# A change to a kernel

A Trainium2 kernel in raw Bass. Each change is traced through the code before it is run; then its result is given, and at the end why.

## The inputs

From the reference program:

~~~python
kernel_name = 'mk_prb_d2_jaxref_r8_0b889a'
~~~

The reference program's inputs, by name, type and shape:

~~~text
L0_attn_x: float32 [4, 512, 256]
L0_attn_Wz: float32 [256, 256]
L0_attn_bz: float32 [256]
L0_attn_Wn: float32 [256, 256]
L0_attn_bn: float32 [256]
L0_ffn_router_w: float32 [8, 256]
L0_ffn_gate_w: float32 [8, 256, 176]
L0_ffn_up_w: float32 [8, 256, 176]
L0_ffn_down_w: float32 [8, 176, 256]
L0_ffn_s_gate_w: float32 [256, 352]
L0_ffn_s_gate_b: float32 [352]
L0_ffn_s_up_w: float32 [256, 352]
L0_ffn_s_up_b: float32 [352]
L0_ffn_s_down_w: float32 [352, 256]
L0_ffn_s_down_b: float32 [256]
L1_attn_W_DKV_w: float32 [64, 256]
L1_attn_W_DKV_b: float32 [64]
L1_attn_W_UK_w: float32 [2048, 64]
L1_attn_W_UK_b: float32 [2048]
L1_attn_W_UV_w: float32 [2048, 64]
L1_attn_W_UV_b: float32 [2048]
L1_attn_W_KR_w: float32 [64, 128]
L1_attn_W_KR_b: float32 [64]
L1_attn_W_DQ_w: float32 [192, 256]
L1_attn_W_DQ_b: float32 [192]
L1_attn_W_UQ_w: float32 [2048, 192]
L1_attn_W_UQ_b: float32 [2048]
L1_attn_W_QR_w: float32 [64, 128]
L1_attn_W_QR_b: float32 [64]
L1_attn_W_O_w: float32 [256, 2048]
L1_attn_W_O_b: float32 [256]
L1_ffn_w_router: float32 [8, 256]
L1_ffn_wg: float32 [8, 640, 256]
L1_ffn_wu: float32 [8, 640, 256]
L1_ffn_wd: float32 [8, 256, 640]
L1_ffn_sg: float32 [2, 640, 256]
L1_ffn_su: float32 [2, 640, 256]
L1_ffn_sd: float32 [2, 256, 640]
~~~

## The kernel

This version passes the check below. Parts that the changes do not touch are left out, as marked.

~~~python
from contextlib import ExitStack
import concourse.bass as bass
from concourse import mybir
F32 = mybir.dt.float32
F32R = mybir.dt.float32r
I32 = mybir.dt.int32
U32 = mybir.dt.uint32
ALU = mybir.AluOpType
ACT = mybir.ActivationFunctionType
AX = mybir.AxisListType
P = 128
BATCH, SEQ, DIM = 4, 512, 256
TOKENS = BATCH * SEQ
NT = TOKENS // P
TPC = SEQ // P
KD = DIM // P
E = 8
TOPK = 2
MAX_TILES = (TOPK * TOKENS + E * (P - 1)) // P
SLOTS = MAX_TILES * P
EPS = 1e-5
PAIRS = NT // 2
# ... lines 23 to 28 left out
NSH = 2
def split_passes(a, b):
    return [(a[0], b[0]), (a[1], b[0]), (a[0], b[1])]
class Ctx:
    kept, phase = [], []
    def __init__(self, nc, stack):
        self.nc, self.stack = nc, stack
    def sb(self, name, shape, dt=F32):
        t = self.stack.enter_context(self.nc.sbuf_tensor(name, shape, dt))
        return t
    def sem(self, name):
        keep = name.startswith(("out_stored", "scattered", "gathered", "weights_in"))
        s = self.nc.alloc_semaphore(name=name)
        (self.kept if keep else self.phase).append(s)
        return s
def chain(engine, sem):
    count = [0]
    def link(ins):
        count[0] += 1
        ins.then_inc(sem, 1)
        engine.wait_ge(sem, count[0])
    return link
# ... lines 51 to 128 left out
def norm_route_scalar(act, G, n, ps, softmax):
# ... lines 130 to 135 left out
    if softmax:
        act.wait_ge(n.rmax_ready, 1)
        act.activation(n.rexp[:, :, :], n.probs[:, :, :], ACT.Exp).then_inc(n.score_ready, 1)
    else:
        act.wait_ge(n.rmax_ready, 1)
        act.activation(n.rexp[:, :, :], n.probs[:, :, :], ACT.Exp, scale=-1.0).then_inc(n.score_ready, 1)
def norm_route_vector(dve, G, n, ps, x, x_landed, softmax):
# ... lines 143 to 147 left out
    for t in range(NT):
        if x_landed is not None and t % TPC == 0:
            dve.wait_ge(x_landed[t // TPC], 16)
        dve.bn_stats(n.stats[:, t, :], x[:, t, :]).then_inc(n.stat_done, 1)
# ... lines 152 to 172 left out
    def each(a):
        return a.unsqueeze(2).to_broadcast(wide)
    if softmax:
# ... lines 176 to 182 left out
        link(dve.tensor_tensor(n.probs[:, :, :], n.rexp[:, :, :], each(n.rmax[:, :]), ALU.mult))
    else:
        dve.wait_ge(n.logits_done, 1)
        dve.tensor_scalar(n.probs[:, :, :], ps[:, 4, 0:P].rearrange("p (t e) -> p t e", e=E), -88.0, None, ALU.max
# ... lines 187 to 234 left out
def scatter_gpsimd(pool, G, n, sorted_x):
    for r in range(TOPK):
        pool.wait_ge(n.slots_ready, r + 1)
        for t in range(NT):
            pool.wait_ge(n.xn_ready, t + 1)
            pool.indirect_dma_start(sorted_x[:, :], bass.IndirectOffsetOnAxis(ap=G.slot[:, r, t:t + 1], axis=0),
                                    n.xn[:, t, :], None).then_inc(n.scattered, 16)
class Routed:
    def __init__(self, c, L, hidden, rows, banks):
        self.L, self.I, self.rows, self.n = L, hidden, rows, hidden // rows
# ... lines 245 to 269 left out
    def step(t, load):
        if load:
            row = sp.snap(P * t + P)
            sp.wait_ge(R.x_tr, t + 1)
            sp.dma_start(R.xg[:, :], sorted_x[bass.ds(row, P), :]).then_inc(R.x_in, 16)
        row = sp.snap(P * t - P)
        sp.wait_ge(R.y_up, t)
        sp.dma_start(sorted_y[bass.ds(row, P), :], R.y[:, :]).then_inc(R.y_stored, 16)
# ... lines 278 to 284 left out
def rtensor(pe, G, R, W, ps, eid_ready, weights_landed):
    wide, down0 = 2 * R.I, KD * 2 * R.I
    def x_transposes(value):
        pe.wait_ge(R.x_in, 16 * value)
        for k in range(KD):
            last = pe.transpose(ps[:, 4, k * P:(k + 1) * P], R.xg[:, k * P:(k + 1) * P], G.ident[:, :])
        last.then_inc(R.x_tr, 1)
    def gate_up(t, value):
        e = pe.value_load(G.eid[0:1, bass.ds(t, 1)], min_val=0, max_val=E - 1)
        at = pe.snap(e * R.stride)
        if weights_landed is not None:
            ready = pe.snap(16 * e + 16)
            pe.wait_ge(weights_landed, ready)
# ... lines 298 to 304 left out
    def down(t, value, before):
        e = pe.value_load(G.eid[0:1, bass.ds(t, 1)], min_val=0, max_val=E - 1)
        at = pe.snap(e * R.stride)
        pe.wait_ge(R.h_up, value)
        if before is not None:
            pe.wait_ge(R.y_up, before)
        for c in range(R.n):
            last = pe.matmul(ps[:, 7, 0:DIM], R.hT[:, c * P:(c + 1) * P],
                             W[0:R.rows, bass.ds(at + (down0 + c * DIM), DIM)], start=(c == 0), stop=(c == R.n - 1))
        last.then_inc(R.dn_done, 1)
    def h_transposes(value):
        pe.wait_ge(R.h_done, value)
        for c in range(R.n):
            last = pe.transpose(ps[0:R.rows, 5 + c // 4, (c % 4) * P:(c % 4) * P + P],
                                R.h[:, c * R.rows:(c + 1) * R.rows], G.ident[:, :])
        last.then_inc(R.h_tr, 1)
# ... lines 321 to 338 left out
def rscalar(act, R, ps):
    gw = R.banks // 2 if R.banks > 1 else 1
    def x_up(value):
        act.wait_ge(R.x_tr, value)
        act.activation(R.xT[:, :], ps[:, 4, 0:DIM], ACT.Copy).then_inc(R.x_up, 1)
    def silu(value):
        act.wait_ge(R.gu_done, value)
        src = ps[:, 0, 0:R.I] if R.banks == 1 else ps[:, 0:gw, 0:R.width]
        dst = R.silu[:, :] if R.banks == 1 else R.silu[:, :].rearrange("p (b w) -> p b w", b=gw)
        act.activation(dst, src, ACT.Silu).then_inc(R.silu_done, 1)
    def y_up(value, stored):
        act.wait_ge(R.dn_done, value)
        if stored is not None:
            act.wait_ge(R.y_stored, stored)
        act.activation(R.y[:, :], ps[:, 7, 0:DIM], ACT.Copy).then_inc(R.y_up, 1)
# ... lines 354 to 366 left out
def rvector(dve, R, ps):
    gw = R.banks // 2 if R.banks > 1 else 1
    def h(value):
        dve.wait_ge(R.silu_done, value)
        up = ps[:, 0, R.I:2 * R.I] if R.banks == 1 else ps[:, gw:2 * gw, 0:R.width]
        dst, s = (R.h[:, :], R.silu[:, :]) if R.banks == 1 else (
            R.h[:, :].rearrange("p (b w) -> p b w", b=gw), R.silu[:, :].rearrange("p (b w) -> p b w", b=gw))
        dve.tensor_tensor(dst, up, s, ALU.mult).then_inc(R.h_done, 1)
    def h_up(value):
        dve.wait_ge(R.h_tr, value)
        n = min(R.n, 4)
        if R.n > 4:
            dve.tensor_copy(R.hT[:, 4 * P:R.n * P], ps[0:R.rows, 6, 0:(R.n - 4) * P])
        dve.tensor_copy(R.hT[:, 0:n * P], ps[0:R.rows, 5, 0:n * P]).then_inc(R.h_up, 1)
# ... lines 381 to 385 left out
def gather_gpsimd(pool, G, R, sorted_y, first, second, gathered):
    pool.wait_ge(R.y_stored, 16 * MAX_TILES)
    for t in range(NT):
        for r, dst in enumerate((first, second)):
            pool.indirect_dma_start(dst[:, t, :], None, sorted_y[:, :],
                                    bass.IndirectOffsetOnAxis(ap=G.slot[:, r, t:t + 1], axis=0)
                                    ).then_inc(gathered[t // TPC], 16)
def combine_vector(dve, G, acc, first, second, gathered, summed):
    for t in range(NT):
        dve.wait_ge(gathered[t // TPC], 16 * TOPK * TPC)
        dve.scalar_tensor_tensor(out=acc[:, t, :], in0=first[:, t, :], scalar=G.weight[:, 0, t:t + 1],
                                 in1=acc[:, t, :], op0=ALU.mult, op1=ALU.add).then_inc(summed, 1)
        dve.wait_ge(summed, 2 * t + 1)
        dve.scalar_tensor_tensor(out=acc[:, t, :], in0=second[:, t, :], scalar=G.weight[:, 1, t:t + 1],
                                 in1=acc[:, t, :], op0=ALU.mult, op1=ALU.add).then_inc(summed, 1)
class LoopChain:
    def __init__(self, engine, sem, i, per):
        self.engine, self.sem, self.i, self.per, self.k = engine, sem, i, per, 0
    def __call__(self, ins):
        self.k += 1
        ins.then_inc(self.sem, 1)
        self.engine.wait_ge(self.sem, self.per * self.i + self.k)
    def close(self):
        assert self.k == self.per
def split_gpsimd(pool, raw, hi, lo, landed, steps, count):
    if landed is not None:
        pool.wait_ge(landed, 16)
    pool.tensor_copy(hi, raw).then_inc(steps, 1)
    pool.wait_ge(steps, count + 1)
    pool.tensor_tensor(lo, raw, hi, ALU.subtract).then_inc(steps, 1)
    return count + 2
# ... lines 417 to 455 left out
def layer0(nc, G, ps, A, sorted_x, sorted_y, x_dram):
    with ExitStack() as stack:
        c = Ctx(nc, stack)
        n = NormRoute(c, 0)
        R = Routed(c, 0, I0, C0, 1)
        x = c.sb("x", [P, NT, DIM])
        W = c.sb("experts0", [P, E * R.stride])
# ... lines 463 to 484 left out
        GATE, UP = [6, 4, 6], [7, 5, 7]
# ... lines 486 to 488 left out
        CHUNK = TPC * DIM
# ... lines 490 to 508 left out
            def _(pool):
                k = split_gpsimd(pool, gw[:, :, :], gw_hi[:, :, :], gw_lo[:, :, :], gw_in, wsplit, 0)
                k = split_gpsimd(pool, su[:, :, :], su_hi[:, :, :], su_lo[:, :, :], su_in, wsplit, k)
                k = split_gpsimd(pool, sd[:, :, :], sd_hi[:, :, :], sd_lo[:, :, :], sd_in, wsplit, k)
                k = split_gpsimd(pool, db[:, :], db_hi[:, :], db_lo[:, :], db_in, wsplit, k)
                pool.wait_ge(zeroed, 16)
                scatter_gpsimd(pool, G, n, sorted_x)
                gather_gpsimd(pool, G, R, sorted_y, n.xn, x, gathered)
# ... lines 517 to 578 left out
                    def silu(ci):
                        rows = S0[ci]
                        act.wait_ge(gate_done, 3 * i + (ci + 1))
                        act.activation(hf[0:rows, ci, :], ps[0:rows, GATE[ci], :], ACT.Silu,
                                       bias=sb[0:rows, ci:ci + 1]).then_inc(silu_done, 1)
                    def round_h(ci):
                        rows = S0[ci]
                        act.wait_ge(hf_done, 3 * i + (ci + 1))
                        act.activation(hs_hi[0:rows, ci, :], hf[0:rows, ci, :], ACT.Copy).then_inc(hhi_done, 1)
# ... lines 588 to 605 left out
                    def gru(e):
                        dve.wait_ge(gates_done, 6 * i + (5 + e))
                        link(dve.scalar_tensor_tensor(out=s[:, e, :], in0=ps[:, KD + e, :], scalar=gb05[:, e:e + 1],
                                                      in1=s[:, e, :], op0=ALU.add, op1=ALU.max))
                        link(dve.tensor_tensor(z[:, e, :], z[:, e, :], s[:, e, :], ALU.mult))
                        dve.tensor_tensor_scan(h[:, e, :], keep[:, e, :], z[:, e, :], 0.5, ALU.mult,
                                               ALU.add).then_inc(gru_h, 1)
                    def shared(ci):
                        rows = S0[ci]
                        dve.wait_ge(up_done, 3 * i + (ci + 1))
                        dve.wait_ge(silu_done, 3 * i + (ci + 1))
                        dve.scalar_tensor_tensor(out=hf[0:rows, ci, :], in0=ps[0:rows, UP[ci], :],
                                                 scalar=sb[0:rows, 3 + ci:4 + ci], in1=hf[0:rows, ci, :],
                                                 op0=ALU.add, op1=ALU.mult).then_inc(hf_done, 1)
                    def rest(ci):
                        rows = S0[ci]
                        dve.wait_ge(hhi_done, 3 * i + (ci + 1))
                        dve.tensor_tensor(hs_lo[0:rows, ci, :], hf[0:rows, ci, :], hs_hi[0:rows, ci, :],
                                          ALU.subtract).then_inc(hs_split, 1)
# ... lines 625 to 642 left out
def layer1_shared(nc, G, ps, A, sorted_x):
    with ExitStack() as stack:
        c = Ctx(nc, stack)
        n = NormRoute(c, 1)
        NC = I1 // C1
# ... lines 648 to 659 left out
            def _(sp):
                sp.dma_start(n.rw[:, :, :], A["L1_router"]).then_inc(n.rw_landed, 16)
                sp.dma_start(raw[:, :], A["s1"][:, 0, :]).then_inc(raw_in, 16)
                sp.wait_ge(wsplit, 2)
                sp.dma_start(raw[:, :], A["s1"][:, 1, :]).then_inc(raw_in, 16)
            @block.gpsimd
            def _(pool):
                split_gpsimd(pool, raw[:, :], w_hi[:, :], w_lo[:, :], raw_in, wsplit, 0)
                scatter_gpsimd(pool, G, n, sorted_x)
                pool.wait_ge(n.scattered, 16 * TOPK * NT)
            def down(pe, i, ci):
                if ci == 0:
                    pe.wait_ge(acc_free, i + 1)
                pe.wait_ge(hs_split, NC * i + (ci + 1))
                for t in range(TPC):
                    h2 = [a[:, ci, t * P:(t + 1) * P] for a in (hs_hi, hs_lo)]
                    w2 = [w[:, down0 + ci * DIM:down0 + (ci + 1) * DIM] for w in (w_hi, w_lo)]
                    for q, (a, b) in enumerate(split_passes(h2, w2)):
                        last = pe.matmul(ps[:, 4 + t, 0:DIM], a, b, start=(ci == 0 and q == 0),
                                         stop=(ci == NC - 1 and q == 2))
                return last
# ... lines 681 to 713 left out
                        def silu(ci):
                            act.wait_ge(gate_done, NC * i + (ci + 1))
                            if ci >= 2:
                                act.wait_ge(hs_split, NC * i + (ci - 1))
                            act.activation(hf[:, ci % 2, :], ps[:, 2 * (ci % 2), :], ACT.Silu).then_inc(silu_done, 1)
                        def round_h(ci):
                            act.wait_ge(hf_done, NC * i + (ci + 3))
                            act.activation(hs_hi[:, ci, :], hf[:, ci % 2, :], ACT.Copy).then_inc(hhi_done, 1)
# ... lines 722 to 741 left out
                        def product(ci):
                            dve.wait_ge(up_done, NC * i + (ci + 1))
                            dve.wait_ge(silu_done, NC * i + (ci + 1))
                            dve.tensor_tensor(hf[:, ci % 2, :], ps[:, 2 * (ci % 2) + 1, :], hf[:, ci % 2, :], ALU.mult
                                              ).then_inc(hf_done, 1)
                        def rest(ci):
                            dve.wait_ge(hhi_done, NC * i + (ci + 1))
                            dve.tensor_tensor(hs_lo[:, ci, :], hf[:, ci % 2, :], hs_hi[:, ci, :], ALU.subtract
                                              ).then_inc(hs_split, 1)
# ... lines 751 to 758 left out
def layer1_routed(nc, G, ps, A, sorted_x, sorted_y, W):
    with ExitStack() as stack:
        c = Ctx(nc, stack)
        R = Routed(c, 1, I1, C1, 4)
# ... lines 763 to 765 left out
            def _(sp):
                rsync(sp, R, sorted_x, sorted_y, (ready, 1))
            @block.gpsimd
            def _(pool):
                pool.sem_inc(ready, 1)
                for e in range(E):
                    pool.dma_start(W[:, e * R.stride:(e + 1) * R.stride],
                                   A["e1"][:, e * R.stride:(e + 1) * R.stride]).then_inc(weights_in, 16)
                    pool.wait_ge(weights_in, 16 * (e + 1))
            @block.tensor
            def _(pe):
                rtensor(pe, G, R, W, ps, ready, weights_in)
            @block.scalar
            def _(act):
                rscalar(act, R, ps)
            @block.vector
            def _(dve):
                rvector(dve, R, ps)
HEADS, HD = 16, 128
QC, KVC = 192, 64
QR = [96, 97]
HP = HEADS // 2
HALF = 2
SCALE = float(HD) ** -0.5
def attention(nc, G, ps, A, sorted_y, out_dram, stored):
    with ExitStack() as stack:
# ... lines 792 to 794 left out
        M = c.sb("M", [P, HP, DIM])
# ... lines 796 to 819 left out
def absorb(nc, c, G, ps, A, N_hi, N_lo, U_hi, U_lo, M, obias, onesrow, dq_hi, dq_lo, dk_hi, dk_lo, dq_b, dk_b,
# ... lines 821 to 824 left out
    GH = 4
    with nc.Block() as block:
        @block.sync
        def _(sp):
            sp.dma_start(uq[:, :, :], A["uq"]).then_inc(q_in, 16)
            sp.dma_start(uk[:, :, :], A["uk"]).then_inc(k_in, 16)
            sp.dma_start(uv[:, :, :], A["uv"]).then_inc(v_in, 16)
            sp.dma_start(wo[:, :, :], A["wo"]).then_inc(o_in, 16)
            sp.dma_start(dq[:, :, :], A["dq"]).then_inc(d_in, 16)
            sp.dma_start(dk[:, :, :], A["dk"]).then_inc(d_in, 16)
            sp.dma_start(dq_b[:, :], A["dq_b"]).then_inc(b_in, 16)
            sp.dma_start(dk_b[:, :], A["dk_b"]).then_inc(b_in, 16)
            sp.dma_start(uv_b[:, :], A["uv_b"]).then_inc(b_in, 16)
            sp.dma_start(o_b[:, :], A["o_b"]).then_inc(b_in, 16)
            sp.wait_ge(b_in, 64)
        @block.gpsimd
        def _(pool):
            pool.memset(onesrow[:, :], 1.0)
            pool.wait_ge(d_in, 32)
            pool.tensor_copy(dq_hi[:, :, :], dq[:, :, :]).then_inc(dhi, 1)
            pool.tensor_copy(dk_hi[:, :, :], dk[:, :, :]).then_inc(dhi, 1)
            pool.wait_ge(dhi, 2)
            pool.tensor_tensor(dq_lo[:, :, :], dq[:, :, :], dq_hi[:, :, :], ALU.subtract).then_inc(dsplit, 1)
            pool.tensor_tensor(dk_lo[:, :, :], dk[:, :, :], dk_hi[:, :, :], ALU.subtract).then_inc(dsplit, 1)
            pool.wait_ge(dsplit, 2)
        @block.tensor
        def _(pe):
# ... lines 852 to 861 left out
            pe.wait_ge(v_in, 32)
            for p in range(HP):
                if p >= 2:
                    pe.wait_ge(m_up, 2 * (p - 1))
# ... lines 866 to 876 left out
        def _(act):
            for g in range(HEADS // GH):
                for ch in range(2):
                    act.wait_ge(n_mm, 2 * g + ch + 1)
                    src = ps[0:QR[ch], 2 * (g % 2) + ch, 0:GH * (KVC + 1)].rearrange("p (h c) -> p h c", h=GH)
                    dst = N_hi[0:QR[ch], ch, :].rearrange("p (h c) -> p h c", c=KVC)[:, GH * g:GH * (g + 1), :]
                    act.activation(dst, src[:, :, 0:KVC], ACT.Copy).then_inc(n_hi, 1)
                    act.activation(U_hi[0:QR[ch], ch, GH * g:GH * (g + 1)], src[:, :, KVC], ACT.Copy).then_inc(n_hi, 1)
        @block.vector
        def _(dve):
            for g in range(HEADS // GH):
                for ch in range(2):
# ... lines 889 to 894 left out
                    dve.tensor_tensor(lo, src[:, :, 0:KVC], hi, ALU.subtract).then_inc(n_lo, 1)
            for p in range(HP):
                dve.wait_ge(m_mm, p + 1)
                for r in range(2):
# ... lines 899 to 912 left out
        def span(b):
            return slice(b * SEQ, (b + 1) * SEQ)
# ... lines 915 to 964 left out
                        act.wait_ge(cq_mm, 2 * b + 2)
                        for m in range(2):
                            act.activation(cq[0][0:QR[0], m, span(b)], ps[0:QR[0], bank + m, :], ACT.Identity,
                                           bias=dq_b[:, m:m + 1]).then_inc(cq_hi, 1)
                    if b >= 1:
                        a, bank = b - 1, 4 * ((b - 1) % 2)
                        act.wait_ge(tr_mm, 2 * a + 1)
                        act.activation(vall[:, 0, a * TPC:(a + 1) * TPC, :],
                                       ps[:, bank + 3, :].rearrange("p (t c) -> p t c", t=TPC)[:, :, 0:KVC], ACT.Copy
                                       ).then_inc(vall_hi, 1)
            @block.vector
            def _(dve):
                for b in range(BATCH + 1):
                    if b < BATCH:
                        bank = 4 * (b % 2)
                        dve.wait_ge(ckv_hi, b + 1)
                        dve.scalar_tensor_tensor(out=ckv[1][:, span(b)], in0=ps[:, bank + 2, :], scalar=dk_b[:, 0:1],
                                                 in1=ckv[0][:, span(b)], op0=ALU.add, op1=ALU.subtract
                                                 ).then_inc(ckv_lo, 1)
                        for m in range(2):
                            dve.wait_ge(cq_hi, 2 * b + (m + 1))
                            dve.scalar_tensor_tensor(out=cq[1][0:QR[0], m, span(b)], in0=ps[0:QR[0], bank + m, :],
                                                     scalar=dq_b[:, m:m + 1], in1=cq[0][0:QR[0], m, span(b)],
                                                     op0=ALU.add, op1=ALU.subtract).then_inc(cq_lo, 1)
                    if b >= 1:
                        a, bank = b - 1, 4 * ((b - 1) % 2)
                        dve.wait_ge(tr_mm, 2 * a + 2)
                        dve.tensor_copy(vall[:, 1, a * TPC:(a + 1) * TPC, :],
                                        ps[:, bank + 2, :].rearrange("p (t c) -> p t c", t=TPC)[:, :, 0:KVC]
                                        ).then_inc(vall_lo, 1)
                        dve.wait_ge(qb_mm, b)
                        dve.tensor_copy(qb[:, a * TPC:(a + 1) * TPC, :],
                                        ps[:, bank, 0:TPC * HEADS].rearrange("p (t h) -> p t h", t=TPC)
                                        ).then_inc(qb_up, 1)
            @block.gpsimd
            def _(pool):
                for i, (part, value) in enumerate(((v1[:, :, KVC:P], 1.0), (v0[:, :, KVC:P], 0.0))):
                    pool.memset(part.bitcast(F32), value).then_inc(ones_set, 1)
                    pool.wait_ge(ones_set, i + 1)
                pool.wait_ge(ob_up, 1)
                for b in range(BATCH):
                    pool.wait_ge(cq_mm, 2 * b + 2)
                    for part in range(2):
                        pool.memset(cq[part][QR[0]:QR[1], 1, span(b)].bitcast(F32), 1.0 - part).then_inc(ones_set, 1)
                        pool.wait_ge(ones_set, 2 * b + (part + 3))
                    tiles = G.acc[:, b * TPC:(b + 1) * TPC, :]
                    pool.tensor_tensor(tiles, tiles, obias_all[:, :].unsqueeze(1).to_broadcast([P, TPC, DIM]), ALU.add
                                       ).then_inc(ob_add, 1)
                    pool.wait_ge(ob_add, b + 1)
def attend(nc, c, G, ps, sorted_y, out_dram, stored, N, M, cq, ckv, vall, v1, v0, qb):
    ckc = [c.sb(f"ckc_{s}", [P, SEQ], F32R) for s in ("hi", "lo")]
    qs = c.sb("qs", [P, 4, SEQ], F32R)
    mx, full, shift = c.sb("mx", [P, TPC]), c.sb("full", [P, TPC]), c.sb("shift", [P, 2, TPC])
    diag = c.sb("diag", [P, 2, TPC, P], F32R)
    pf = c.sb("pf", [P, 2, HALF * SEQ])
    p_hi, p_lo = c.sb("p_hi", [P, 2, HALF * SEQ], F32R), c.sb("p_lo", [P, 2, HALF * SEQ], F32R)
    num, den = c.sb("num", [P, 2, SEQ]), c.sb("den", [P, 2, SEQ])
    O = c.sb("O", [P, HP, SEQ])
    index, wfix = c.sb("index", [P, TOPK, TPC], U32), c.sb("wfix", [P, TOPK, TPC])
    rows = c.sb("rows", [P, TOPK, TPC, DIM])
    (ckc_hi, ckc_lo, v1_up, v0_up, qp_mm, q_hi, q_lo, mx_mm, mx_done, full_done, shift_done, diag_done, st_mm,
     exps, lo_a, lo_b, pv_mm, drained, inverted, normed, op_mm, oadd, fixed, gathered, summed) = (
         c.sem(f"{s}_at") for s in (
             "ckc_hi", "ckc_lo", "v1_up", "v0_up", "qp_mm", "q_hi", "q_lo", "mx_mm", "mx_done", "full_done",
             "shift_done", "diag_done", "st_mm", "exps", "lo_a", "lo_b", "pv_mm", "drained", "inverted", "normed",
             "op_mm", "oadd", "fixed", "gathered", "summed"))
    QB, PVB = 6, 7
    LEAD = 4
    HC = SEQ // 2
    ROUTED = TOPK * TPC
    def heads(b, h):
        return HEADS * b + h
    def sequences(engine, step, tail):
        for s in range(LEAD):
            step(0, s, False)
        with engine.Fori(0, BATCH - 1) as b:
            for s in range(LEAD, HEADS + LEAD):
                step(b, s, False)
        for s in range(LEAD, HEADS + 1):
            step(BATCH - 1, s, True)
        tail(BATCH - 1)
    def begins(b):
        return isinstance(b, int) and b == 0
    def normalised(s):
        return ((s - 3) // 2, 0) if s % 2 else ((s - 4) // 2, 1)
    def nothing(b):
        pass
    with nc.Block() as block:
        @block.sync
        def _(sp):
            for b in range(BATCH):
                sp.wait_ge(oadd, 2 * b + 2)
                sp.dma_start(out_dram.rearrange("(t p) d -> p t d", p=P)[:, b * TPC:(b + 1) * TPC, :],
                             G.acc[:, b * TPC:(b + 1) * TPC, :]).then_inc(stored, 16)
            sp.wait_ge(stored, 16 * BATCH)
        @block.gpsimd
        def _(pool):
            def make_diag(b, h):
                pool.wait_ge(shift_done, heads(b, h + 1))
                pool.tensor_tensor(diag[:, h % 2, :, :], G.ident[:, :].unsqueeze(1).to_broadcast([P, TPC, P]),
                                   shift[:, h % 2, :].unsqueeze(2).to_broadcast([P, TPC, P]), ALU.mult
                                   ).then_inc(diag_done, 1)
            def normalise(b, s):
                p, half = normalised(s)
                pool.wait_ge(inverted, 2 * HP * b + (2 * p + half + 1))
                cols = slice(half * HC, (half + 1) * HC)
                pool.tensor_tensor(O[:, p % HP, cols], num[:, p % 2, cols], den[:, p % 2, cols], ALU.mult
                                   ).then_inc(normed, 1)
            def step(b, s, last):
                k = s % HEADS
                if k == 0 and s < HEADS or s == HEADS and not last:
                    here = b + s // HEADS
                    if s == HEADS:
                        pool.wait_ge(summed, ROUTED * b + ROUTED)
                    pool.tensor_copy(index[:, :, :], G.slot[:, :, bass.ds(TPC * here, TPC)]).then_inc(fixed, 1)
                    pool.tensor_copy(wfix[:, :, :], G.weight[:, :, bass.ds(TPC * here, TPC)]).then_inc(fixed, 1)
                    pool.wait_ge(fixed, 2 * here + 2)
                if not (last and s + 1 >= HEADS):
                    make_diag(b, s + 1)
                if k < ROUTED and not (last and s >= HEADS):
                    r, j = k % TOPK, k // TOPK
                    pool.indirect_dma_start(rows[:, r, j, :], None, sorted_y[:, :],
                                            bass.IndirectOffsetOnAxis(ap=index[:, r, j:j + 1], axis=0)
                                            ).then_inc(gathered, 16)
                if s == HEADS + 3:
                    pool.wait_ge(op_mm, 2 * b + 1)
                if s >= 3:
                    normalise(b, s)
                if not (last and s >= HEADS):
                    pool.wait_ge(exps, 4 * HEADS * b + (4 * s + 4))
                    for i in range(2):
                        cols = slice(i * SEQ, (i + 1) * SEQ)
                        pool.tensor_tensor(p_lo[:, 1, cols], pf[:, 1, cols], p_hi[:, 1, cols], ALU.subtract
                                           ).then_inc(lo_b, 1)
                if s == HEADS + 3:
                    pool.wait_ge(op_mm, 2 * b + 2)
            def tail(b):
                normalise(b, HEADS + 1)
                normalise(b, HEADS + 2)
            make_diag(0, 0)
            sequences(pool, step, tail)
        @block.tensor
        def _(pe):
            def q_proj(b, p, first=False):
                if not first:
                    pe.wait_ge(q_lo, heads(b, 2 * p))
                    if p == HP + 3:
                        pe.wait_ge(oadd, 2 * b + 2)
                here = b + p // HP
                for ch in range(2):
                    at = 2 * (p % HP) * KVC
                    n2 = [w[0:QR[ch], ch, at:at + 2 * KVC] for w in N]
                    c2 = [w[0:QR[ch], ch, bass.ds(SEQ * here, SEQ)] for w in cq]
                    for q, (u, v) in enumerate(split_passes(n2, c2)):
                        done = pe.matmul(ps[:, QB, :], u, v, start=(ch == 0 and q == 0), stop=(ch == 1 and q == 2))
                done.then_inc(qp_mm, 1)
            def maxima(b, h, half, first=False):
                if half == 0:
                    pe.wait_ge(q_lo, heads(b, h + 1))
                if not first:
                    pe.wait_ge(mx_done, 2 * HEADS * b + (2 * h + half))
                for i in range(2):
                    t = 2 * half + i
                    done = pe.matmul(ps[:, i, :], qs[:, h % 4, t * P:(t + 1) * P],
                                     ckv[0][:, bass.ds(SEQ * (b + h // HEADS), SEQ)], start=True, stop=True)
                done.then_inc(mx_mm, 1)
            def scores(b, h, half, first=False):
                if half == 0:
                    pe.wait_ge(diag_done, heads(b, h + 1))
                    if h % HEADS == 0:
                        pe.wait_ge(ckc_hi, b + (h // HEADS + 1))
                        pe.wait_ge(ckc_lo, b + (h // HEADS + 1))
                if not first:
                    pe.wait_ge(exps, 4 * HEADS * b + (4 * (h - 1) + 2 * half + 2))
                for i in range(HALF):
                    t, out = HALF * half + i, ps[:, 2 + 2 * half + i, :]
                    pe.matmul(out, ckc[0][:, t * P:(t + 1) * P], qs[:, h % 4, :], start=True, stop=False)
                    pe.matmul(out, ckc[1][:, t * P:(t + 1) * P], qs[:, h % 4, :], start=False, stop=False)
                    done = pe.matmul(out, G.ones[:, :], diag[:, h % 2, :, :].rearrange("p t c -> p (t c)"),
                                     start=False, stop=True)
                done.then_inc(st_mm, 1)
            def values(b, h, half, first=False):
                if half == 0:
                    if not first:
                        pe.wait_ge(drained, 2 * HEADS * b + 2 * h)
                    if h % HEADS == 0:
                        pe.wait_ge(v1_up, b + (h // HEADS + 1))
                        pe.wait_ge(v0_up, b + (h // HEADS + 1))
                    pe.wait_ge(lo_a, heads(b, h + 1))
                for i in range(HALF):
                    if half == 1:
                        pe.wait_ge(lo_b, 2 * HEADS * b + (2 * h + i + 1))
                    t, cols = HALF * half + i, slice(i * SEQ, (i + 1) * SEQ)
                    for q, (u, v) in enumerate(((v1, p_hi), (v1, p_lo), (v0, p_hi))):
                        done = pe.matmul(ps[:, PVB, :], u[:, t, :], v[:, half, cols],
                                         start=(t == 0 and q == 0), stop=(t == TPC - 1 and q == 2))
                if half == 1:
                    done.then_inc(pv_mm, 1)
            def output(b, half, last=False):
                pe.wait_ge(normed, 2 * HP * b + (2 * (HP - 1) + half + 1))
                pe.wait_ge(q_lo, heads(b, HEADS) if last else heads(b, HEADS + 4))
                if half == 1:
                    pe.wait_ge(oadd, 2 * b + 1)
                for i in range(2):
                    t = 2 * half + i
                    for p in range(HP):
                        done = pe.matmul(ps[:, QB, i * DIM:(i + 1) * DIM], O[:, p, t * P:(t + 1) * P], M[:, p, :],
                                         start=(p == 0), stop=(p == HP - 1))
                done.then_inc(op_mm, 1)
            def step(b, s, last):
                here, more, first = not (last and s >= HEADS), not (last and s + 1 >= HEADS), begins(b) and s == 0
                if more:
                    maxima(b, s + 1, 0)
                if not first:
                    values(b, s - 1, 0, begins(b) and s == 1)
                if here:
                    scores(b, s, 0, first)
                if more:
                    maxima(b, s + 1, 1)
                if not first:
                    values(b, s - 1, 1)
                if s == HEADS + 3:
                    output(b, 1)
                if here:
                    scores(b, s, 1, first)
                if s == HEADS + 2:
                    output(b, 0)
                if s % 2 == 1 and not (last and (s + 3) // 2 >= HP):
                    q_proj(b, (s + 3) // 2)
            def tail(b):
                output(b, 0, True)
                output(b, 1, True)
            q_proj(0, 0, True)
            q_proj(0, 1)
            maxima(0, 0, 0, True)
            maxima(0, 0, 1)
            sequences(pe, step, tail)
        @block.scalar
        def _(act):
            def q_up(b, p):
                act.wait_ge(qp_mm, HP * b + (p + 1))
                for r in range(2):
                    act.activation(qs[0:KVC, (2 * p + r) % 4, :], ps[r * KVC:(r + 1) * KVC, QB, :],
                                   ACT.Copy).then_inc(q_hi, 1)
            def fix_keys(here):
                act.activation(ckc[0][:, :], ckv[0][:, bass.ds(SEQ * here, SEQ)].bitcast(F32), ACT.Copy
                               ).then_inc(ckc_hi, 1)
            def fix_values(here):
                act.activation(v1[:, :, 0:KVC], vall[:, 0, bass.ds(TPC * here, TPC), :].bitcast(F32), ACT.Copy
                               ).then_inc(v1_up, 1)
            def exponentials(b, s, half):
                src = ps[:, 2 + 2 * half:4 + 2 * half, :].rearrange("p b c -> p (b c)")
                if not (begins(b) and s == 0):
                    if half == 0:
                        act.wait_ge(lo_a, heads(b, s))
                    else:
                        act.wait_ge(lo_b, 2 * HEADS * b + 2 * s)
                act.activation(pf[:, half, :], src, ACT.Exp, scale=SCALE).then_inc(exps, 1)
                act.activation(p_hi[:, half, :], src, ACT.Exp, scale=SCALE).then_inc(exps, 1)
            def drain(b, h):
                p, at = h // 2, (h % 2) * KVC
                act.wait_ge(pv_mm, heads(b, h + 1))
                if h % 2 == 0 and not (begins(b) and p < 2):
                    act.wait_ge(normed, 2 * HP * b + 2 * (p - 1))
                act.activation(num[at:at + KVC, p % 2, :], ps[0:KVC, PVB, :], ACT.Copy).then_inc(drained, 1)
                act.activation(den[at:at + KVC, p % 2, :], ps[KVC:P, PVB, :], ACT.Copy).then_inc(drained, 1)
            def step(b, s, last):
                here = not (last and s >= HEADS)
                if here:
                    act.wait_ge(st_mm, 2 * HEADS * b + (2 * s + 1))
                    exponentials(b, s, 0)
                if not (begins(b) and s == 0):
                    drain(b, s - 1)
                if s == HEADS and not last:
                    fix_values(b + 1)
                if here:
                    act.wait_ge(st_mm, 2 * HEADS * b + (2 * s + 2))
                    if s == HEADS - 1 and not last:
                        fix_keys(b + 1)
                    exponentials(b, s, 1)
                if s % 2 == 1 and not (last and (s + 3) // 2 >= HP):
                    q_up(b, (s + 3) // 2)
            q_up(0, 0)
            q_up(0, 1)
            fix_keys(0)
            fix_values(0)
            sequences(act, step, nothing)
        @block.vector
        def _(dve):
            def q_rest(b, p):
                for r in range(2):
                    h = 2 * p + r
                    dve.wait_ge(q_hi, heads(b, h + 1))
                    dve.tensor_tensor(qs[KVC:P, h % 4, :], ps[r * KVC:(r + 1) * KVC, QB, :],
                                      qs[0:KVC, h % 4, :], ALU.subtract).then_inc(q_lo, 1)
            def fix_keys(here):
                dve.tensor_copy(ckc[1][:, :], ckv[1][:, bass.ds(SEQ * here, SEQ)]).then_inc(ckc_lo, 1)
            def fix_values(here):
                dve.tensor_copy(v0[:, :, 0:KVC], vall[:, 1, bass.ds(TPC * here, TPC), :]).then_inc(v0_up, 1)
            def row_max(b, h, half):
                dve.wait_ge(mx_mm, 2 * HEADS * b + (2 * h + half + 1))
                dve.tensor_reduce(mx[:, 2 * half:2 * half + 2], ps[:, 0:2, :], AX.X, ALU.max).then_inc(mx_done, 1)
            def row_shift(b, h):
                bias = qb[:, bass.ds(TPC * (b + h // HEADS), TPC), h % HEADS]
                dve.wait_ge(mx_done, 2 * HEADS * b + (2 * h + 2))
                dve.tensor_tensor(full[:, :], mx[:, :], bias, ALU.add).then_inc(full_done, 1)
                dve.wait_ge(full_done, heads(b, h + 1))
                dve.tensor_tensor(shift[:, h % 2, :], bias, full[:, :], ALU.subtract).then_inc(shift_done, 1)
            def invert(b, s):
                p, half = normalised(s)
                dve.wait_ge(drained, 2 * HEADS * b + 4 * (p + 1))
                part = den[:, p % 2, half * HC:(half + 1) * HC]
                dve.reciprocal(part, part).then_inc(inverted, 1)
            def add_output(b, half):
                dve.wait_ge(op_mm, 2 * b + (half + 1))
                dve.wait_ge(summed, ROUTED * b + ROUTED)
                tiles = G.acc[:, bass.ds(TPC * b + 2 * half, 2), :].rearrange("p t d -> p (t d)")
                dve.tensor_tensor(tiles, ps[:, QB, :], tiles, ALU.add).then_inc(oadd, 1)
            def add_routed(b, k):
                r, j = k % TOPK, k // TOPK
                tile = G.acc[:, bass.ds(TPC * b + j, 1), :].rearrange("p a d -> p (a d)")
                dve.wait_ge(gathered, 16 * ROUTED * b + 16 * ROUTED)
                if r > 0:
                    dve.wait_ge(summed, ROUTED * b + k)
                dve.scalar_tensor_tensor(out=tile, in0=rows[:, r, j, :], scalar=wfix[:, r, j:j + 1], in1=tile,
                                         op0=ALU.mult, op1=ALU.add).then_inc(summed, 1)
            def step(b, s, last):
                here, more = not (last and s >= HEADS), not (last and s + 1 >= HEADS)
                if more:
                    row_max(b, s + 1, 0)
                if s == HEADS + 3:
                    add_output(b, 0)
                if s >= 3:
                    invert(b, s)
                if more:
                    row_max(b, s + 1, 1)
                    row_shift(b, s + 1)
                if s == HEADS and not last:
                    dve.wait_ge(pv_mm, heads(b, HEADS))
                    fix_values(b + 1)
                if here:
                    dve.wait_ge(exps, 4 * HEADS * b + (4 * s + 2))
                    dve.tensor_tensor(p_lo[:, 0, :], pf[:, 0, :], p_hi[:, 0, :], ALU.subtract).then_inc(lo_a, 1)
                if s == HEADS - 1 and not last:
                    dve.wait_ge(st_mm, 2 * HEADS * b + 2 * HEADS)
                    fix_keys(b + 1)
                if s == HEADS + 3:
                    add_output(b, 1)
                if s % 2 == 1 and not (last and (s + 3) // 2 >= HP):
                    q_rest(b, (s + 3) // 2)
                if ROUTED <= s < 2 * ROUTED:
                    add_routed(b, s - ROUTED)
            def tail(b):
                invert(b, HEADS + 1)
                invert(b, HEADS + 2)
                add_output(b, 0)
                add_output(b, 1)
            q_rest(0, 0)
            q_rest(0, 1)
            fix_keys(0)
            fix_values(0)
            row_max(0, 0, 0)
            row_max(0, 0, 1)
            row_shift(0, 0)
            sequences(dve, step, tail)
def program(nc, A, x_dram, out_dram):
    sorted_x = nc.dram_tensor("sorted_x", (SLOTS, DIM), F32, kind="Internal").ap()
    sorted_y = nc.dram_tensor("sorted_y", (SLOTS, DIM), F32, kind="Internal").ap()
    class G:
        pass
    with ExitStack() as stack:
        Ctx.kept, Ctx.phase = [], []
        c = Ctx(nc, stack)
        ps = stack.enter_context(nc.psum_tensor("ps", [P, 8, 512], F32))
        stored = c.sem("out_stored")
        G.acc = c.sb("acc", [P, NT, DIM])
        G.xT_hi = c.sb("xT_hi", [P, KD, TOKENS], F32R)
        G.xT_lo = c.sb("xT_lo", [P, KD, TOKENS], F32R)
        make_constants(nc, c, G)
        layer0(nc, G, ps, A, sorted_x, sorted_y, x_dram)
        layer1_shared(nc, G, ps, A, sorted_x)
        stride1 = KD * 2 * I1 + (I1 // C1) * DIM
        with nc.sbuf_tensor("experts1", [P, E * stride1], F32) as W:
            layer1_routed(nc, G, ps, A, sorted_x, sorted_y, W)
        nc.clear_and_free_semaphores(Ctx.phase)
        nc.all_engine_barrier()
        attention(nc, G, ps, A, sorted_y, out_dram, stored)
def kernel(**inputs):
    import numpy as np
    import concourse.bacc as bacc
    from concourse.bass_utils import run_bass_kernel_spmd
    a = {k: np.asarray(v) for k, v in inputs.items()}
    def rows(w, p=P):
        return w.reshape(-1, p, w.shape[-1]).transpose(1, 0, 2)
    def cols(v):
        out = np.zeros((-(-v.size // P), P), v.dtype)
        out.reshape(-1)[:v.size] = v
        return out.T
    def padded(w):
        out = np.zeros((-(-w.shape[0] // P) * P, w.shape[1]), w.dtype)
        out[:w.shape[0]] = w
        return rows(out)
    def experts(gate, up, down, p):
        gu = np.concatenate([gate, up], 2)
        ne = gu.shape[0]
        gu = gu.reshape(ne, KD, P, -1).transpose(2, 0, 1, 3).reshape(P, ne, -1)
        d = down.reshape(ne, -1, p, DIM).transpose(2, 0, 1, 3).reshape(p, ne, -1)
        dp = np.zeros((P,) + d.shape[1:], d.dtype)
        dp[:p] = d
        return np.concatenate([gu, dp], 2).reshape(P, -1)
    host = {
        "L0_router": rows(a["L0_ffn_router_w"].T),
        "gru_w": rows(np.concatenate([a["L0_attn_Wz"].T, a["L0_attn_Wn"].T], 1)),
        "gru_b": np.concatenate([cols(a["L0_attn_bz"]), cols(a["L0_attn_bn"])], 1),
        "s0_gu": rows(np.concatenate([a["L0_ffn_s_gate_w"], a["L0_ffn_s_up_w"]], 1)),
        "s0_d": padded(a["L0_ffn_s_down_w"]),
        "s0_b": np.concatenate([cols(a["L0_ffn_s_gate_b"]), cols(a["L0_ffn_s_up_b"])], 1),
        "s0_db": a["L0_ffn_s_down_b"].reshape(1, DIM),
        "e0": experts(a["L0_ffn_gate_w"], a["L0_ffn_up_w"], a["L0_ffn_down_w"], C0),
    }
    bias_column = lambda w, b, n: np.concatenate([w.reshape(HEADS, HD, n), b.reshape(HEADS, HD, 1)], 2)
    host.update({
        "L1_router": rows(a["L1_ffn_w_router"].T),
        "s1": experts(a["L1_ffn_sg"].transpose(0, 2, 1), a["L1_ffn_su"].transpose(0, 2, 1),
                      a["L1_ffn_sd"].transpose(0, 2, 1), C1).reshape(P, NSH, -1),
        "e1": experts(a["L1_ffn_wg"].transpose(0, 2, 1), a["L1_ffn_wu"].transpose(0, 2, 1),
                      a["L1_ffn_wd"].transpose(0, 2, 1), C1),
        "uq": bias_column(a["L1_attn_W_UQ_w"], a["L1_attn_W_UQ_b"], QC).transpose(1, 0, 2),
        "uk": bias_column(a["L1_attn_W_UK_w"], a["L1_attn_W_UK_b"], KVC).transpose(1, 0, 2),
        "uv": a["L1_attn_W_UV_w"].reshape(HEADS, HD, KVC).transpose(1, 0, 2),
        "wo": a["L1_attn_W_O_w"].reshape(DIM, HEADS, HD).transpose(2, 1, 0),
        "dq": rows(a["L1_attn_W_DQ_w"].T),
        "dk": rows(np.concatenate([a["L1_attn_W_DKV_w"].T] * 2, 1)),
        "dq_b": a["L1_attn_W_DQ_b"].reshape(2, QR[0]).T,
        "dk_b": np.concatenate([a["L1_attn_W_DKV_b"]] * 2).reshape(P, 1),
        "uv_b": a["L1_attn_W_UV_b"].reshape(HEADS, HD).T,
        "o_b": a["L1_attn_W_O_b"].reshape(1, DIM),
    })
    host = {k: np.ascontiguousarray(v) for k, v in host.items()}
    x = np.ascontiguousarray(a["L0_attn_x"]).reshape(TOKENS, DIM)
    nc = bacc.Bacc("TRN2", target_bir_lowering=False, num_devices=1)
    A = {k: nc.dram_tensor(f"in_{k}", v.shape, F32, kind="ExternalInput").ap() for k, v in host.items()}
    x_dram = nc.dram_tensor("in_x", x.shape, F32, kind="ExternalInput").ap()
    out_dram = nc.dram_tensor("out", (TOKENS, DIM), F32, kind="ExternalOutput").ap()
    program(nc, A, x_dram, out_dram)
    arrays = {f"in_{k}": v for k, v in host.items()}
    arrays["in_x"] = x
    r = run_bass_kernel_spmd(nc, [arrays], core_ids=[0])
    return r.results[0]["out"].reshape(BATCH, SEQ, DIM)
~~~

## The check

Each version is built for the chip and then run in the instruction-level simulator with its race detector on. The run must end, and the outputs must be finite and agree with the reference within bounds. A version can fail by a data race, a semaphore race, a deadlock, NaN or inf, wrong values, a read of memory that it has not written, or a refusal by the build. The simulator fills memory that was never written with NaN and refuses most reads of bytes that still belong to an earlier tile. The race detector takes semaphore waits and drains, with what follows from them, as order. Queue order serves between TensorE's matmuls and transposes, except in the row-tile case below; on another engine it does not order a compute instruction's write after an earlier compute instruction's read, whatever the distance. It also counts as data races, when nothing orders them, two engines on one PSUM bank and 32-partition quadrant, reads included; two matmuls from different row tiles of one tiling mode into one bank and quadrant; and two Pool instructions in which different Q7 cores both read or both write the same 16 partitions, the cores being counted from each operand's start partition. A wait on an engine's compute instruction covers its earlier compute instructions. Most reads of SBUF or PSUM bytes last written under another tensor's name are refused, padding included.

## Change 1, to the kernel above

~~~diff
--- before.py
+++ after.py
@@ -1162,7 +1162,7 @@
                     done.then_inc(pv_mm, 1)
             def output(b, half, last=False):
                 pe.wait_ge(normed, 2 * HP * b + (2 * (HP - 1) + half + 1))
-                pe.wait_ge(q_lo, heads(b, HEADS) if last else heads(b, HEADS + 4))
+                pe.wait_ge(q_lo, heads(b, HEADS) if last else heads(b, HEADS + 6))
                 if half == 1:
                     pe.wait_ge(oadd, 2 * b + 1)
                 for i in range(2):
@@ -1294,6 +1294,8 @@
                     row_max(b, s + 1, 0)
                 if s == HEADS + 3:
                     add_output(b, 0)
+                if s % 2 == 0 and s > 0 and not (last and (s + 2) // 2 >= HP):
+                    q_rest(b, (s + 2) // 2)
                 if s >= 3:
                     invert(b, s)
                 if more:
@@ -1310,8 +1312,6 @@
                     fix_keys(b + 1)
                 if s == HEADS + 3:
                     add_output(b, 1)
-                if s % 2 == 1 and not (last and (s + 3) // 2 >= HP):
-                    q_rest(b, (s + 3) // 2)
                 if ROUTED <= s < 2 * ROUTED:
                     add_routed(b, s - ROUTED)
             def tail(b):
~~~

### Trace

1. Hunk 1 (tensor queue, `output`): the non-last `q_lo` wait goes from `heads(b, HEADS + 4)` to `heads(b, HEADS + 6)`, that is 16b+20 to 16b+22. It guards PSUM bank `QB`=6. Hunk 2 (vector `step`): adds `q_rest(b, (s + 2) // 2)` at even s>0, after `row_max(b, s + 1, 0)` and before `invert`. It reads bank 6 and `qs[0:KVC]`, writes `qs[KVC:P]`, waits `q_hi`, increments `q_lo`. Hunk 3: removes `q_rest(b, (s + 3) // 2)` at odd s, late in the step.

2. Is every p still produced once, in order? Prologue s=0..3: old s=1,3 gave p=2,3; new s=2 gives p=2 only. Loop s=4..19: old p=4..11; new s=4,6,...,18 gives p=3..10. The next trip's p=3 equals p=11 of the previous one, since heads(b,22)=heads(b+1,6). Last part s=4..16: s=4 gives 3, s=12 gives 7, s=14 gives 8, which `(s + 2) // 2 >= HP` stops. Each p comes once: `q_lo` reaches 6 after the prologue, 16b+22 after trip b, 64 at the end.

3. Do the producers still match? `q_proj` and `q_up` remain at odd s=2p-3; `q_rest(p)` is now at s=2p-2. At the trip boundary, trip b at s=19 runs `q_up(b, 11)`, bringing `q_hi` to 16b+24. Next, `q_rest(b+1, 3)` at s=4 waits for 16(b+1)+7=16b+23, then 16b+24. Both are met.

4. Does `maxima` get its query in time? At step s it waits `q_lo >= heads(b, s+2)`. At s=5 that is 7, and q_rest(3) at vector step 4 supplies 7 and 8. At s=4 it is 6, already supplied. At s=17 it is 19, and q_rest(9) at step 16 supplies 19 and 20. `scores` of a head follows its `maxima` on the same tensor queue, so the wait covers it too.

5. Can the earlier position within step s close a cycle? Take s=6, p=4. q_rest(4) waits `q_hi` 9 and 10 from scalar step 5, which needs `qp_mm` 5 from tensor step 5. That `q_proj` waits `q_lo` 8, from vector step 4. Scalar step 5 otherwise needs `lo_a` 5 and `st_mm` 12, plus `lo_b` 10, `pv_mm` 5 and `normed` 2; these come from vector step 4, tensor step 5 and pool step 4. Tensor step 5 also uses `mx_done` 13: `maxima(6, 1)` needs `row_max(6, 0)`, in vector step 5. Nothing upstream needs vector step 6, so no loop closes here.

6. Can hunk 1 hang? `output(b, 0)` runs last in tensor step 18, waiting for 16b+22. q_rest(b,10) is in vector step 18, behind `row_max(b, 19, 0)`, whose `mx_mm` comes from `maxima(b, 19, 0)` at the head of tensor step 18. Its `q_hi` comes from scalar step 17. The `normed` wait needs only 16b+15, from pool step 17. `output(b, 1)` at s=19 finds 22 already reached. Its `oadd` wait is met by `add_output(b, 0)`, after `row_max(b, 20, 0)` at vector step 19, while `maxima(b, 20, 0)` was issued earlier. No hang.

7. Is bank 6 overwritten or shared while q_rest reads it? `q_proj(b, p)` waits `q_lo >= heads(b, 2 * p)`, which is all of q_rest(p-1). `output(b, 0)` would overwrite p=10's result; the old count 20 would leave q_rest(10)'s reads exposed in the new place, but 22 covers both halves. The Trainium skill says two engines in one bank and quadrant collide even when both read. Scalar reads rows 0-63 then 64-127, and each vector read follows `q_hi` for its own half; scalar's second half and vector's first lie in different quadrants. Between `output` and p=11, `pe.wait_ge(oadd, 2 * b + 2)` holds `q_proj`.

8. Are `qs` slots free? q_rest(4) at step 6 writes slots 0 and 1, last used by heads 4 and 5. `q_hi` follows scalar's `st_mm` 12 wait, which covers `scores(5, 1)` and earlier tensor reads. In the other direction, `q_up(p)` overwrites rows 0-63 read by q_rest(p-2); `qp_mm` follows `q_lo >= 2p`, beyond q_rest(p-2).

9. Neighbours: `row_max` uses banks 0-1 and `mx`; `invert` uses `den`. Neither touches bank 6 or `qs`. Operands are unchanged: one PSUM and one SBUF input, fp32-width. The removed block carried only the `q_hi` waits, which moved with it. In the tail, `output(b, 0, True)` waits 64, reached by q_rest(7) at s=12.

10. Weighing: the riskiest access is q_rest(b,10) reading bank 6 beside `output(b, 0)`, closed by `heads(b, HEADS + 6)`. Counts, slots and boundaries agree and no cycle appears. The left-out lines concern other phases and latent projection. The forecast is a pass.

Verdict before the run: it passes the check (chance of passing: 94 in 100).

### Result

The version passed the check.

## Why change 1 passed

A near version failed with a data race:

~~~text
PsumBankConflict: PSUM bank conflict (core 0): PE WRITE(ps) and the earlier DVE READ(ps) both use PSUM bank 6, partitions 0-31, and nothing orders them: the earlier instruction is DVE instruction #797 and engine PE is only synchronized with DVE instructions through #796.
Prior Instruction I-6963 : DVE TensorTensor wait:S[q_hi_at]>=R[DVE_tmp_6960] out=[dt.float32r@qs_set+131072:[[2048, 64], [1, 512]]] in=[dt.float32@ps_set+3072:[[4096, 64], [1, 512]], dt.float32r@qs_set:[[2048, 64], [1, 512]]] op=AluOpType.subtract  update:S[q_lo_at]++1
[cut]
~~~

From that version to this one:

~~~diff
--- before.py
+++ after.py
@@ -1163,5 +1163,5 @@
             def output(b, half, last=False):
                 pe.wait_ge(normed, 2 * HP * b + (2 * (HP - 1) + half + 1))
-                pe.wait_ge(q_lo, heads(b, HEADS) if last else heads(b, HEADS + 4))
+                pe.wait_ge(q_lo, heads(b, HEADS) if last else heads(b, HEADS + 6))
                 if half == 1:
                     pe.wait_ge(oadd, 2 * b + 1)
~~~

The fragile place is bank `QB`=6 between `q_rest(b, 10)` and `output(b, 0)`. Both now run in step 18. `q_rest(b, 10)` follows `row_max(b, 19, 0)`, and `output(b, 0)` overwrites the query projection it reads. The line that orders them is `heads(b, HEADS + 6)`: q_lo 16b+22 is reached only when both halves of `q_rest(b, 10)` are done.

The near version keeps 16b+20, which is only `q_rest(b, 9)`. Its message shows a DVE subtract on `ps_set+3072` (6 × 512, bank 6), partitions 0-63, writing `qs` slot 0, and a PE write with nothing ordering them. The pair is likely the first half of `q_rest(b, 10)` (head 20, slot 0) and `output(b, 0)`; the PE instruction is cut.

In the kernel before the change, 20 was enough. There `q_rest(b, 10)` stood at the end of vector step 17, ahead of `row_max(b, 19, 0)`. `maxima(b, 19, 1)` waits mx_done for that `row_max`, and a wait on an engine's compute instruction covers its earlier compute instructions. After the move that `row_max` comes first, so the cover is gone.

The deciding rule is bank × quadrant exclusion between engines. The message states the conflict, and the Trainium skill's PSUM page calls it a hardware error. A chip run is not run.

The trace in hindsight. The forecast was right. Step 7 decided it: it says the old count 20 "would leave q_rest(10)'s reads exposed in the new place, but 22 covers both halves". The near version's message bears out the first part and the passing run the second. Step 6 showed the larger count cannot hang, since 22 is supplied in vector step 18 without `output(b, 0)`. Recounted, q_lo is 6 after the prologue, 16b+22 after trip b and 64 at the end. The trace did not name what made 20 sufficient before the move: mx_done through `row_max(b, 19, 0)`. Step 5 followed one step of the loop only, s=6; the pass settles its deadlock doubt for the simulator. No step rested on left-out lines.

To carry over. When a PSUM read is moved past another instruction on its engine, list which later waits covered it only through that instruction, and check that the overwriting matmul's explicit wait count now includes the read itself.
